# A change to a kernel

A Trainium2 kernel in raw Bass. Each change is traced through the code before it is run; then its result is given, and at the end why.

## The inputs

The reference program's inputs, by name, type and shape:

~~~text
r_user_rep: float32 [512, 512]
r_indices: int32 [512, 50]
L0_rec_item_embeddings: float32 [12500, 512]
L0_rec_W_fuse: float32 [1024, 512]
L0_rec_b_fuse: float32 [512]
L0_rec_W_proj: float32 [512, 12500]
L0_rec_b_proj: float32 [12500]
~~~

## The kernel

This version passes the check below. Parts that the changes do not touch are left out, as marked.

~~~python
from contextlib import ExitStack
import concourse.bass as bass
from concourse import mybir
P = 128
F32 = mybir.dt.float32
F32R = mybir.dt.float32r
I32 = mybir.dt.int32
ALU = mybir.AluOpType
ACT = mybir.ActivationFunctionType
AX_X = mybir.AxisListType.X
TILES = 4
HK = 4
CHUNK = 500
RESIDENT = 8
ROUNDS = 8
UNITS = 7
SLOTS = (11, 11, 17, 17)
LISTING = 2
LISTED = 7
SORTED = 24
RING = 9
USES = tuple(n + (t < LISTING) for t, n in enumerate(SLOTS))
START = tuple(sum(USES[:t]) for t in range(TILES))
HOME_AT = (2, 2, 2, 2)
LAPS_AT = (8, 8, 7, 7)
DVE_FIRST = 7
PE_FIRST = SLOTS[0] - DVE_FIRST
PE_LAST = 0
AHEAD = 5
TURN_EVERY = RESIDENT + 1
HOME_AFTER = (0, 7, 6, 6)
FAR = 1024.0
OUT_SLOTS = 3
BIAS_SLOTS = 8
LO_ROW = 32
def retrieval_scores(nc, user_t_in, indices, table, w_fuse, b_fuse, last_item, w_proj, b_proj, out):
    H, B = user_t_in.shape
    K = indices.shape[1] // TILES
    V = table.shape[0]
    CHUNKS = V // CHUNK
    LAST = V - 1
    COLUMNS = SORTED + K
    assert B == TILES * P and H == HK * P and V % CHUNK == 0 and CHUNKS == RESIDENT + 1 + 2 * ROUNDS
    assert max(SLOTS) + 2 < SORTED < K and AHEAD + 2 * (RESIDENT - 2) == SLOTS[-1] and SLOTS[0] + 2 + LISTED <= SORTED
    user_dram = user_t_in.rearrange("(k p) n -> k p n", p=P)
    wf_dram = w_fuse.rearrange("(s k p) n -> s p k n", s=2, p=P)
    bp_dram = b_proj.rearrange("(a v) -> a v", a=1)
    out_dram = out.rearrange("(t p) v -> t p v", p=P)
    out_pairs = out.rearrange("(q s p) v -> s p q v", q=2, s=2, p=P)
    with ExitStack() as ctx:
        def sb(name, shape, dt=F32):
            return ctx.enter_context(nc.sbuf_tensor(name, shape, dt))
        def sem(name):
            return ctx.enter_context(nc.semaphore(name))
        w_hi = sb("w_hi", [P, 2 * UNITS, 2, CHUNK], F32R)
        w_lo = sb("w_lo", [P, 2 * UNITS, 2, CHUNK], F32R)
        w_raw = sb("w_raw", [P, 2, HK, CHUNK])
        f_hi = sb("f_hi", [P, TILES, HK, P], F32R)
# ... lines 59 to 66 left out
        out_sb = sb("out_sb", [P, OUT_SLOTS, CHUNK])
# ... lines 68 to 82 left out
        listing = sb("listing", [P, LISTING, LISTED, 2])
        list_row = sb("list_row", [P, LISTING], I32)
        list_token = sb("list_token", [P, LISTING])
# ... lines 86 to 88 left out
        with ExitStack() as first:
            def fb(name, shape, dt=F32):
                return first.enter_context(nc.sbuf_tensor(name, shape, dt))
# ... lines 92 to 109 left out
        pair_bias = [[t[:, j, 0:CHUNK] for j in range(2)] for t in (
            s_sum[:, :, :].rearrange("p (a b) n -> p a (b n)", a=2), odd_bias)]
        pair_out = [part_out[:, 0, :, :], part_out[:, 1, :, :], out_sb[:, 0:2, :]]
        pairs_ps = [ctx.enter_context(nc.psum_tensor(f"pair{i}", [P, 2, 512], F32)) for i in range(4)]
        banks = [pairs_ps[i // 2][:, i % 2, :] for i in range(8)]
        idx = out_sb[:, 0, 0:TILES * K].bitcast(I32)
        key = out_sb[:, 0, TILES * K:2 * TILES * K]
        flags = out_sb[:, 1, 0:TILES * K]
        bias_rows = total[:, 0:CHUNK]
        bias_split = f_lo[:, TILES - 1, :, :].rearrange("p k n -> p (k n)")[:, 0:CHUNK]
        bias_pick = f_hi[:, TILES - 1, 0, 0:RESIDENT]
        kept = [ret_t[:, k, :] for k in range(HK)] + [out_sb[:, 2, j * P:(j + 1) * P] for j in range(2)]
        places = out_sb[:, 2, 2 * P:3 * P]
        scratch = part_out[:, :, :, :].rearrange("p a b n -> p (a b n)")
        spots = scratch[:, 0:LISTING * LISTED * P].rearrange("p (t j m) -> p t j m", t=LISTING, j=LISTED)
        later = scratch[:, (LISTING * LISTED) * P:(LISTING * LISTED + 1) * P]
        places_i = ring[:, RING - 1, 0:P].bitcast(I32)
        token = listing[:, 0, 0, 1:2]
        fused_ps = banks[0:HK]
        total_ps = banks[4]
        wide_ps = banks[5:8]
        first_ps = wide_ps[2]
        offset_ps = wide_ps[0][:, 0:2 * LISTING]
        list_ps = wide_ps[1][:, 0:2 * LISTING]
        single_ps = banks[0:TILES]
        b_ps, c_ps = pairs_ps[0], pairs_ps[1]
        a_ps = pairs_ps[2:4]
        first_idx_landed = sem("first_idx_landed")
        idx_landed = sem("idx_landed")
        user_landed = [sem(f"user_landed{k}") for k in range(HK)]
        wf_user_landed = [sem(f"wf_user_landed{k}") for k in range(HK)]
        wf_ret_landed = sem("wf_ret_landed")
        last_landed = sem("last_landed")
        bf_landed = sem("bf_landed")
        bias_rows_landed = sem("bias_rows_landed")
        bias_hi_ready = sem("bias_hi_ready")
        bias_lo_ready = sem("bias_lo_ready")
        w_landed = [[sem(f"w_landed{e}_{h}") for h in range(2)] for e in range(4)]
        bias_landed = [sem(f"bias_landed{s}") for s in range(BIAS_SLOTS)]
        out_stored = [sem(f"out_stored{s}") for s in range(OUT_SLOTS)]
# ... lines 150 to 155 left out
        spots_ready = sem("spots_ready")
        packed = sem("packed")
        listed = sem("listed")
        list_kept = sem("list_kept")
        padded = sem("padded")
        zeroed = sem("zeroed")
        total_zeroed = sem("total_zeroed")
        ident_ready = sem("ident_ready")
        dve_step = sem("dve_step")
# ... lines 165 to 210 left out
        def raw_of(c):
            return c % 4
        def raw_uses(c):
            return c // 4 + 1
        def chunk_unit(of, c, k):
            if c % RESIDENT == 0:
                return (w0_hi, w0_lo)[of][:, k:k + 2, :]
            return (w_hi, w_lo)[of][:, 2 * (c - 1) + k // 2, :, :]
        def chunk_rows(of, c, k):
            if c % RESIDENT == 0:
                return (w0_hi, w0_lo)[of][:, k, :]
            return (w_hi, w_lo)[of][:, 2 * (c - 1) + k // 2, k % 2, :]
        def pair_chunk(i, j):
            return RESIDENT + 1 + 2 * i + j
        def pair_raw(i, j):
            return (2 + j) if i % 2 else (1 - j)
        def b_block(i, k, j):
            return raws[pair_raw(i, j)][:, 2 * k:2 * k + 2, :]
        def unit(of, i, u):
            return (w_hi, w_lo)[of][:, UNITS * (i % 2) + u, :, :]
        B11, T2, B21, T3, T1, T4, B22 = range(UNITS)
        def unit_source(i, u):
            return {B11: b_block(i, 0, 0), B21: b_block(i, 1, 0), B22: b_block(i, 1, 1), T3: b_block(i, 0, 1),
                    T1: t_sums[:, 0, :, :], T2: t_sums[:, 1, :, :], T4: t_sums[:, 1, :, :]}[u]
        def units_made(i, u):
            return UNITS * i + u + 1
        def pair_loads(i):
            return i // 2 + 1
        def static(t):
            return SLOTS[t] + 1
        def place(t, i):
            return (START[t] + i) % RING
        def slot_uses(t, i):
            return (START[t] + i) // RING + 1
        def last_add(t):
            return SLOTS[t] - 1 - PE_LAST if t == 1 else SLOTS[t] - 1
        def adds_done(t, i):
            return (DVE_FIRST if t else 0) + sum(last_add(u) + 1 for u in range(1, t)) + i + 1
        def turn_bank(t):
            return wide_ps[(TURN_EVERY * t - 1) % 3] if t else first_ps
        def group_bank(t, c):
            return wide_ps[(TURN_EVERY * t + c) % 3]
        def group_of(t, c):
            return TILES * c + t if c >= RESIDENT else RESIDENT * t + c
        def wait_evacuated(engine, g):
            if g < RESIDENT:
                engine.wait_ge(first_evacuated, g + 1)
            else:
                engine.wait_ge(evacuated, g - RESIDENT + 1)
        block = ctx.enter_context(nc.Block())
        @block.sync
        def _(sp):
            def load_chunk(c):
                for h in range(2):
                    if c >= 4:
                        sp.wait_ge(lo_ready, 2 * (c - 4) + h + 1)
                    sp.dma_start(raws[raw_of(c)][:, 2 * h:2 * h + 2, :], w_proj[c, :, 2 * h:2 * h + 2, :])\
                      .then_inc(w_landed[raw_of(c)][h], 16)
            def load_bias(c):
                sp.dma_start(bias[:, c % BIAS_SLOTS:c % BIAS_SLOTS + 1, 0:CHUNK],
                             bp_dram[:, c * CHUNK:(c + 1) * CHUNK].unsqueeze(1).to_broadcast([P, 1, CHUNK]))\
                  .then_inc(bias_landed[c % BIAS_SLOTS], 16)
            def store(t, c):
                g = group_of(t, c)
                wait_evacuated(sp, g)
                sp.dma_start(out_dram[t, :, c * CHUNK:(c + 1) * CHUNK], out_sb[:, g % OUT_SLOTS, :])\
                  .then_inc(out_stored[g % OUT_SLOTS], 16)
            sp.dma_start(idx[:, 0:K], indices[:, 0:K]).then_inc(first_idx_landed, 16)
            for k in range(HK):
                sp.dma_start(wf_user[:, k, :], wf_dram[0, :, k, :]).then_inc(wf_user_landed[k], 16)
                if k == 0:
                    sp.dma_start(idx[:, K:TILES * K], indices[:, K:TILES * K]).then_inc(idx_landed, 16)
            sp.dma_start(last_rows[:], last_item.to_broadcast([P, H])).then_inc(last_landed, 16)
            load_chunk(0)
            sp.wait_ge(total_zeroed, 1)
# ... lines 286 to 301 left out
            def load_block(i, k, j):
                sp.dma_start(b_block(i, k, j), w_proj[pair_chunk(i, j), :, 2 * k:2 * k + 2, :])\
                  .then_inc(pair_landed[pair_raw(i, j)][k], 16)
            def load_pair(i):
                for j in range(2):
                    for k in range(2):
                        load_block(i, k, j)
            def load_pair_bias(i):
                for j in range(2):
                    c = pair_chunk(i, j)
                    sp.dma_start(pair_bias[i % 2][j].unsqueeze(1),
                                 bp_dram[:, c * CHUNK:(c + 1) * CHUNK].unsqueeze(1).to_broadcast([P, 1, CHUNK]))\
                      .then_inc(pair_bias_landed[i % 2][j], 16)
            def store_pair(i, n):
                e = 4 * i + n
                half, j = ((0, 0), (1, 1), (1, 0), (0, 1))[n]
                c = pair_chunk(i, j)
                sp.wait_ge(pair_evacuated, e + 1)
                sp.dma_start(out_pairs[half, :, :, c * CHUNK:(c + 1) * CHUNK], pair_out[e % OUT_SLOTS])\
                  .then_inc(pair_stored[e % OUT_SLOTS], 16)
# ... lines 322 to 373 left out
        def _(pool):
# ... lines 375 to 377 left out
            nc.gpsimd.iota(places_i, pattern=[[1, P]], base=1, channel_multiplier=0).then_inc(numbered, 1)
            nc.gpsimd.iota(list_row[:, 0:1], pattern=[[0, 1]], base=1, channel_multiplier=1).then_inc(numbered, 1)
            pool.wait_ge(zeroed, 1)
            nc.gpsimd.affine_select(out=ident[:], in_=ident[:], compare_op=ALU.not_equal, fill=1.0, base=0,
                                    pattern=[[-1, P]], channel_multiplier=1).then_inc(ident_ready, 1)
            def gather(to, column, **how):
                return nc.gpsimd.indirect_dma_start(
                    out=to, out_offset=None, in_=table,
                    in_offset=bass.IndirectOffsetOnAxis(ap=column, axis=0), **how)
            def place_free(t, i):
# ... lines 388 to 394 left out
                elif u == 0 and j >= DVE_FIRST:
                    pool.wait_ge(slot_summed, j - DVE_FIRST + 1)
                elif j > last_add(u):
                    pool.wait_ge(late_summed, j - last_add(u))
                else:
                    pool.wait_ge(added, adds_done(u, j))
            def gather_home(t):
                if t:
                    pool.wait_ge(home_added, t)
                gather(home[:], rows[:, t, 0:1]).then_inc(home_landed[t], 16)
            def more_laps(t):
                if t == 0:
                    pool.wait_ge(laps_ready, 1)
                pool.wait_ge(rest_ready, t + 1)
                laps = pool.value_load(laps_i[0:1, t:t + 1], min_val=2, max_val=COLUMNS - SLOTS[t])
                with pool.Fori(1, laps) as lap:
                    pool.wait_ge(lap_row_set[t], lap)
                    pool.wait_ge(home_landed[t], lap * 16)
                    pool.sem_inc(lap_ready, 1)
                    gather(home[:], lap_row[:, t:t + 1], compute_op=ALU.add).then_inc(home_landed[t], 16)
            for t in range(TILES):
                for i in range(USES[t]):
# ... lines 417 to 424 left out
                    if i == SLOTS[t]:
                        pool.wait_ge(listed, t + 1)
                    place_free(t, i)
                    skip = {} if t == 0 and i < RING else {"bounds_check": LAST - 1, "oob_is_err": False}
# ... lines 429 to 431 left out
        def _(act):
            for k in range(HK):
                act.dma_start(user_t[:, k, :], user_dram[k]).then_inc(user_landed[k], 16)
            def split_hi(c, halves=(0, 1)):
                for h in halves:
                    act.wait_ge(w_landed[raw_of(c)][h], 16 * raw_uses(c))
                    if c >= RESIDENT and h == 0:
                        act.wait_ge(projected, group_of(TILES - 1, c - RESIDENT) + 1)
                    nc.scalar.copy(chunk_unit(0, c, 2 * h), raws[raw_of(c)][:, 2 * h:2 * h + 2, :])\
                      .then_inc(hi_ready, 1)
            def keep(i):
                nc.scalar.activation(kept[i], ident[:], ACT.Copy, scale=mask[:, 0, DVE_FIRST + i + 1:DVE_FIRST + i + 2])\
                  .then_inc(kept_ready, 1)
            def mean(t):
                act.wait_ge(ret_turned, t + 1)
                if t:
                    act.wait_ge(fused, HK * t)
                for k in range(HK):
                    nc.scalar.mul(ret_t[:, k, :], turn_bank(t)[:, k * P:(k + 1) * P], 1.0 / K).then_inc(ret_ready, 1)
            def fused_hi(t, parts=range(HK)):
                for n in parts:
                    act.wait_ge(fused, HK * t + n + 1)
                    nc.scalar.activation(f_hi[:, t, n, :], fused_ps[n][:, t * P:(t + 1) * P], ACT.Identity,
                                         bias=bf_col[:, n:n + 1]).then_inc(f_hi_ready, 1)
            def keep_last(j):
                act.wait_ge(mask_ready, 2)
                act.wait_ge(fused, HK)
                nc.scalar.activation(ret_t[:, j, :], ident[:], ACT.Copy,
                                     scale=mask[:, 1, last_add(1) + j + 2:last_add(1) + j + 3]).then_inc(kept_ready, 1)
            def evacuate_first(c):
                act.wait_ge(projected, c + 1)
                if c >= OUT_SLOTS:
                    act.wait_ge(out_stored[c % OUT_SLOTS], 16 * (c // OUT_SLOTS))
                nc.scalar.copy(out_sb[:, c % OUT_SLOTS, :], group_bank(0, c)[:, 0:CHUNK]).then_inc(first_evacuated, 1)
            def store_first(c):
                act.wait_ge(first_evacuated, c + 1)
                act.dma_start(out_dram[0, :, c * CHUNK:(c + 1) * CHUNK], out_sb[:, c % OUT_SLOTS, :])\
                  .then_inc(out_stored[c % OUT_SLOTS], 16)
            act.wait_ge(ident_ready, 1)
            act.wait_ge(mask_ready, 1)
            for i in range(PE_FIRST):
                keep(i)
            nc.scalar.copy(bias_pick, ident[:, 0:RESIDENT]).then_inc(bias_hi_ready, 1)
            act.wait_ge(bias_hi_ready, 1)
            nc.scalar.copy(bias_pick[LO_ROW:LO_ROW + RESIDENT, :],
                           ident[LO_ROW:LO_ROW + RESIDENT, LO_ROW:LO_ROW + RESIDENT]).then_inc(bias_hi_ready, 1)
            act.wait_ge(bias_rows_landed, 32)
            nc.scalar.copy(bias_split, bias_rows).then_inc(bias_hi_ready, 1)
            act.wait_ge(packed, LISTING)
            split_hi(0)
            split_hi(1)
            mean(0)
            split_hi(2, (0,))
            act.wait_ge(bf_landed, 16)
            fused_hi(0)
            split_hi(2, (1,))
            split_hi(3)
            for c in range(RESIDENT):
                if c == RESIDENT - 1:
                    mean(1)
                evacuate_first(c)
# ... lines 493 to 495 left out
                if c < 2:
                    split_hi(4, (c,))
                elif c == 2:
                    split_hi(5)
                elif c < 5:
                    split_hi(6, (c - 3,))
                elif c < 7:
                    split_hi(7, (c - 5,))
            fused_hi(1)
# ... lines 505 to 507 left out
            def s_hi_of(q):
                act.wait_ge(s_summed, q + 1)
                nc.scalar.copy(s_hi[:, q, :, :, :].rearrange("p a k n -> p (a k n)"),
                               s_sum[:, :, :].rearrange("p a n -> p (a n)")).then_inc(s_hi_ready, 1)
            def unit_hi_of(i, u):
# ... lines 513 to 520 left out
                elif i == 1:
                    act.wait_ge(projected, group_of(TILES - 1, 1 + (UNITS + u) // 2) + 1)
                elif u in (B21,):
                    act.wait_ge(c_done, i - 1)
# ... lines 525 to 529 left out
            def keep_sum(i, n):
                act.wait_ge(a_done, 4 * i + n + 1)
                if n == 1 and i:
                    act.wait_ge(pair_evacuated, 4 * (i - 1) + 4)
                elif n == 2:
                    act.wait_ge(pair_evacuated, 4 * i + 1)
                elif n == 0 and i:
                    act.wait_ge(pair_evacuated, 4 * (i - 1) + 2)
                nc.scalar.copy(kept_sums[n % 2], a_ps[i % 2][:, :, 0:CHUNK]).then_inc(sum_kept, 1)
            def seed_b(i):
                act.wait_ge(pair_bias_landed[i % 2][1], 16 * (i // 2 + 1))
                if i:
                    act.wait_ge(pair_evacuated, 4 * (i - 1) + 4)
                else:
                    act.wait_ge(evacuated, TILES * RESIDENT - RESIDENT + 2)
                nc.scalar.copy(b_ps[:, :, 0:CHUNK], pair_bias[i % 2][1].unsqueeze(1).to_broadcast([P, 2, CHUNK]))\
                  .then_inc(b_seeded, 1)
            def seed_c(i):
                act.wait_ge(pair_bias_landed[i % 2][0], 16 * (i // 2 + 1))
                if i:
                    act.wait_ge(pair_evacuated, 4 * (i - 1) + 1)
                else:
                    act.wait_ge(evacuated, TILES * RESIDENT - RESIDENT + 4)
                nc.scalar.copy(c_ps[:, :, 0:CHUNK], pair_bias[i % 2][0].unsqueeze(1).to_broadcast([P, 2, CHUNK]))\
                  .then_inc(c_seeded, 1)
# ... lines 555 to 588 left out
        def _(dve):
            steps = [0]
            def then(instruction):
                steps[0] += 1
                instruction.then_inc(dve_step, 1)
                dve.wait_ge(dve_step, steps[0])
            def keys(a, b):
                here, raw = key[:, a:b], idx[:, a:b]
                then(nc.vector.tensor_scalar(here, raw, 0.0, float(V), ALU.is_lt, ALU.mult))
                then(nc.vector.scalar_tensor_tensor(here, raw, float(LAST), here, ALU.min, ALU.add))
                then(nc.vector.tensor_scalar(here, here, 0.0, -1.0, ALU.max, ALU.mult))
            def number():
                dve.wait_ge(numbered, 1)
                then(nc.vector.tensor_copy(places, places_i))
                dve.wait_ge(numbered, 2)
                then(nc.vector.tensor_copy(listing[:, :, :, 1].rearrange("p t j -> p (t j)"),
                                           list_row[:, 0:1].to_broadcast([P, LISTING * LISTED])))
                nc.vector.tensor_scalar(ones[:], token, 0.0, None, ALU.is_gt).then_inc(places_ready, 1)
                nc.vector.tensor_scalar(later, places, token, None, ALU.is_gt).then_inc(places_ready, 1)
            def key_of(t):
                return key[:, t * K:(t + 1) * K] if t < LISTING else rows[:, t, SORTED:COLUMNS].bitcast(F32)
            def sort(t):
                src = key_of(t)
                for n in range(SORTED // 8):
                    top = key_sorted[:, 8 * n:8 * n + 8]
                    then(nc.vector.max(top, src))
                    if t == 0:
                        nc.vector.tensor_scalar(rows[:, t, 8 * n:8 * n + 8], top, -1.0, None, ALU.mult)\
                          .then_inc(rows_ready, 1)
                    rest = key_left[:, n % 2, :]
                    then(nc.vector.match_replace(out=rest, in_to_replace=top, in_values=src, imm_value=-float(LAST)))
                    src = rest
                if t:
                    nc.vector.tensor_scalar(rows[:, t, 0:SORTED], key_sorted[:], -1.0, None, ALU.mult)\
                      .then_inc(rows_ready, 1)
                nc.vector.tensor_scalar(mask[:, t, :], key_sorted[:], -float(LAST), None, ALU.is_gt)\
                  .then_inc(mask_ready, 1)
                nc.vector.tensor_scalar(lap_row[:, t:t + 1], key_sorted[:, static(t):static(t) + 1], -1.0, None, ALU.mult)\
                  .then_inc(lap_row_set[t], 1)
                if t < LISTING:
                    then(nc.vector.tensor_scalar(listing[:, t, :, 0], key_sorted[:, static(t) + 1:static(t) + 1 + LISTED],
                                                 float(LAST), None, ALU.add))
                nc.vector.tensor_scalar(rows[:, t, SORTED:COLUMNS], src, -1.0, None, ALU.mult)\
                  .then_inc(rest_ready, 1)
                dve.wait_ge(mask_ready, t + 1)
                dve.wait_ge(rows_ready, SORTED // 8 + t)
                dve.wait_ge(rest_ready, t + 1)
            def count():
                then(nc.vector.tensor_scalar(flags, key[:], -float(LAST), None, ALU.is_gt))
                then(nc.vector.tensor_reduce(n_inner[:], flags.rearrange("p (t k) -> p t k", k=K), AX_X, ALU.add))
                nc.vector.tensor_scalar(extras[:], n_inner[:, 0:LISTING], -float(static(0) + 1), 0.0, ALU.add, ALU.max)\
                  .then_inc(counted, 1)
                then(nc.vector.tensor_copy(rows[:, LISTING:TILES, SORTED:COLUMNS].bitcast(F32),
                                           key[:, LISTING * K:TILES * K].rearrange("p (t k) -> p t k", k=K)))
            def count_columns():
                first, rest = most[:, 0:LISTING], most[:, LISTING:TILES]
                base = static(TILES - 1) + 1
                dve.wait_ge(counts_moved, 1)
                then(nc.vector.tensor_reduce(most[:], first_ps[:, :].rearrange("a (t p) -> a t p", p=P), AX_X, ALU.max))
                nc.vector.tensor_scalar(over[:, 0, LISTING:TILES], rest, base + 0.5, float(SORTED - base),
                                        ALU.is_gt, ALU.mult)
                then(nc.vector.tensor_scalar(over[:, 0, 0:LISTING], first, static(0) + 1 + LISTED + 0.5, None, ALU.is_gt))
                nc.vector.tensor_scalar(over[:, 1, LISTING:TILES], rest, SORTED + 0.5, float(K), ALU.is_gt, ALU.mult)
                then(nc.vector.scalar_tensor_tensor(too_many[:], offset_ps[:, LISTING:2 * LISTING], P + 0.5,
                                                    over[:, 0, 0:LISTING], ALU.is_gt, ALU.max))
                nc.vector.scalar_tensor_tensor(offset[:], too_many[:], FAR, offset_ps[:, 0:LISTING], ALU.mult, ALU.add)
                nc.vector.tensor_scalar(first, too_many[:], float(COLUMNS - static(0) - 1), float(static(0) + 1),
                                        ALU.mult, ALU.add)
                then(nc.vector.scalar_tensor_tensor(rest, over[:, 0, LISTING:TILES], float(base),
                                                    over[:, 1, LISTING:TILES], ALU.add, ALU.add))
                nc.vector.tensor_scalar(laps_i[:, 0:LISTING], most[0:1, 0:LISTING], float(SLOTS[0]), None, ALU.subtract)\
                  .then_inc(laps_ready, 1)
                nc.vector.tensor_scalar(laps_i[:, LISTING:TILES], most[0:1, LISTING:TILES], float(SLOTS[-1]), None,
                                        ALU.subtract).then_inc(laps_ready, 1)
            def count_left():
                then(nc.vector.tensor_tensor(taken[:, 1, :], n_inner[:], most[:], ALU.min))
                then(nc.vector.tensor_scalar(taken[:, 0, :], n_inner[:], 1.0, None, ALU.max))
                for a, b in ((0, LISTING), (LISTING, TILES)):
                    m = nc.vector.scalar_tensor_tensor(taken[:, 1, a:b], taken[:, 1, a:b], float(static(a)),
                                                       taken[:, 0, a:b], ALU.max, ALU.subtract)
                then(m)
                nc.vector.scalar_tensor_tensor(n_left[:], taken[:, 1, :], float(K), most[:], ALU.add, ALU.subtract)\
                  .then_inc(n_left_ready, 1)
                dve.wait_ge(n_left_ready, 1)
                dve.wait_ge(last_landed, 16)
            def list_spots(t):
                then(nc.vector.scalar_tensor_tensor(spot[:, t, :], places[:, 0:LISTED], offset[:, t:t + 1],
                                                    mask[:, t, static(t) + 1:static(t) + 1 + LISTED], ALU.add, ALU.mult))
                nc.vector.tensor_tensor(spots[:, t, :, :], places.unsqueeze(1).to_broadcast([P, LISTED, P]),
                                        spot[:, t, :].unsqueeze(2).to_broadcast([P, LISTED, P]), ALU.is_equal)\
                  .then_inc(spots_ready, 1)
            def list_rows(t):
                dve.wait_ge(packed, t + 1)
                nc.vector.tensor_scalar(list_row[:, t:t + 1], list_ps[:, 2 * t:2 * t + 1], -1.0, float(LAST),
                                        ALU.mult, ALU.add).then_inc(listed, 1)
                then(nc.vector.tensor_copy(list_token[:, t:t + 1], list_ps[:, 2 * t + 1:2 * t + 2]))
            def list_taken(t):
                if t:
                    dve.wait_ge(fused, HK)
                nc.vector.tensor_scalar(ret_t[:, PE_LAST, :] if t else kept[PE_FIRST], places, list_token[:, t:t + 1],
                                        None, ALU.is_equal).then_inc(list_kept, 1)
            def add(t, i):
                here = ring[:, place(t, i), :]
                dve.wait_ge(slot_landed[place(t, i)], 16 * slot_uses(t, i))
                if t == 0 and i == 0:
                    nc.vector.tensor_scalar(total_ps[:], here, mask[:, 0, 1:2], None, ALU.mult).then_inc(added, 1)
                    return
                if i == 0:
                    dve.wait_ge(last_added, t + 1)
                elif t and i == HOME_AFTER[t] + 1:
                    dve.wait_ge(home_added, t + 1)
                else:
                    dve.wait_ge(added, adds_done(t, i - 1))
                if i == last_add(t):
                    dve.wait_ge(ret_turned, t)
                nc.vector.scalar_tensor_tensor(total[:] if i == last_add(t) else total_ps[:], here,
                                               mask[:, t, i + 1:i + 2], total_ps[:], ALU.mult, ALU.add).then_inc(added, 1)
            def add_last(t):
                share = n_left[:, t:t + 1]
                if t == 0:
                    dve.wait_ge(added, adds_done(0, DVE_FIRST - 1))
                    nc.vector.scalar_tensor_tensor(total_ps[:], last_rows[:], share, total_ps[:], ALU.mult, ALU.add)\
                      .then_inc(last_added, 1)
                    return
                if t == 1:
                    dve.wait_ge(home_added, 1)
                else:
                    dve.wait_ge(added, adds_done(t - 1, last_add(t - 1)))
                nc.vector.tensor_scalar(total_ps[:], last_rows[:], share, None, ALU.mult).then_inc(last_added, 1)
            def add_home(t):
                if t == 0:
                    dve.wait_ge(padded, 1)
                laps = dve.value_load(laps_i[0:1, t:t + 1], min_val=2, max_val=COLUMNS - SLOTS[t])
                if t == 0:
                    dve.wait_ge(last_added, 1)
                else:
                    dve.wait_ge(added, adds_done(t, HOME_AFTER[t]))
                with dve.Fori(1, laps) as lap:
                    dve.wait_ge(home_landed[t], lap * 16 + 16)
                    nc.vector.tensor_copy(lap_row[:, t:t + 1], rows[:, t, bass.ds(lap + static(t), 1)])\
                      .then_inc(lap_row_set[t], 1)
                dve.wait_ge(home_landed[t], laps * 16)
                nc.vector.tensor_tensor(total_ps[:] if t else total[:], total_ps[:], home[:], ALU.add).then_inc(home_added, 1)
            def split_lo(c, halves=(0, 1)):
                for h in halves:
                    dve.wait_ge(hi_ready, 2 * c + h + 1)
                    raw, hi, lo = raws[raw_of(c)], chunk_unit(0, c, 2 * h), chunk_unit(1, c, 2 * h)
                    step = 1 if c < RESIDENT else 2
                    for k in range(0, 2, step):
                        m = nc.vector.tensor_tensor(lo[:, k:k + step, :], raw[:, 2 * h + k:2 * h + k + step, :],
                                                    hi[:, k:k + step, :].bitcast(F32), ALU.subtract)
                    m.then_inc(lo_ready, 1)
            def bias_lo():
                dve.wait_ge(bias_hi_ready, 3)
                nc.vector.tensor_tensor(bias_split[LO_ROW:LO_ROW + RESIDENT, :], bias_rows[LO_ROW:LO_ROW + RESIDENT, :],
                                        bias_split[LO_ROW:LO_ROW + RESIDENT, :].bitcast(F32), ALU.subtract)\
                  .then_inc(bias_lo_ready, 1)
            def fused_lo(t, parts=range(HK)):
                for n in parts:
                    dve.wait_ge(f_hi_ready, HK * t + n + 1)
                    nc.vector.scalar_tensor_tensor(f_lo[:, t, n, :], fused_ps[n][:, t * P:(t + 1) * P],
                                                   bf_col[:, n:n + 1], f_hi[:, t, n, :].bitcast(F32),
                                                   ALU.add, ALU.subtract).then_inc(f_ready, 1)
            def evacuate(t, c):
# ... lines 753 to 760 left out
                else:
                    ps, row = single_ps[t], one_bias[:, 0:CHUNK]
                    if t == 0:
                        dve.wait_ge(one_bias_landed, 16)
                nc.vector.tensor_tensor(out_sb[:, g % OUT_SLOTS, :], ps[:, 0:CHUNK], row, ALU.add).then_inc(evacuated, 1)
            def add_pair(t, i):
                add(t, i)
                add(t, i + 1)
# ... lines 769 to 785 left out
            def s_lo_of(q):
                dve.wait_ge(s_hi_ready, q + 1)
                nc.vector.tensor_tensor(s_lo[:, q, :, :, :].rearrange("p a k n -> p (a k n)"),
                                        s_sum[:, :, :].rearrange("p a n -> p (a n)"),
                                        s_hi[:, q, :, :, :].rearrange("p a k n -> p (a k n)").bitcast(F32),
                                        ALU.subtract).then_inc(s_lo_ready, 1)
# ... lines 792 to 812 left out
            def unit_lo_of(i, u):
                dve.wait_ge(unit_hi, units_made(i, u))
                nc.vector.tensor_tensor(unit(1, i, u), unit_source(i, u), unit(0, i, u).bitcast(F32), ALU.subtract)\
                  .then_inc(unit_lo, 1)
            def evacuate_pair(i, n):
                e = 4 * i + n
                if n == 0:
                    dve.wait_ge(c_done, i + 1)
                    dve.wait_ge(sum_kept, 3 * i + 1)
                    ps, with_it = c_ps, kept_sums[0]
                elif n == 1:
                    dve.wait_ge(b_done, 2 * i + 1)
                    dve.wait_ge(sum_kept, 3 * i + 3)
                    ps, with_it = b_ps, kept_sums[0]
                elif n == 2:
                    dve.wait_ge(a_done, 4 * i + 4)
                    ps, with_it = a_ps[i % 2], pair_bias[i % 2][0].unsqueeze(1).to_broadcast([P, 2, CHUNK])
                else:
                    dve.wait_ge(b_done, 2 * i + 2)
                    ps, with_it = b_ps, kept_sums[1]
                if e >= OUT_SLOTS:
                    dve.wait_ge(pair_stored[e % OUT_SLOTS], 16 * (e // OUT_SLOTS))
                elif e == 2:
                    for s in range(2):
                        dve.wait_ge(out_stored[s], 16 * len(range(s, TILES * (RESIDENT + 1), OUT_SLOTS)))
                nc.vector.tensor_tensor(pair_out[e % OUT_SLOTS], ps[:, :, 0:CHUNK], with_it, ALU.add)\
                  .then_inc(pair_evacuated, 1)
            number()
            dve.wait_ge(first_idx_landed, 16)
            keys(0, K)
            sort(0)
            dve.wait_ge(idx_landed, 16)
            keys(K, TILES * K)
            count()
            sort(1)
            sort(2)
            count_columns()
            list_spots(0)
            for i in range(4):
                add(0, i)
            list_rows(0)
            list_taken(0)
            list_spots(1)
            for i in range(4, DVE_FIRST):
                add(0, i)
            bias_lo()
            count_left()
            add_last(0)
            dve.wait_ge(laps_ready, 2)
            add_home(0)
            split_lo(0)
            list_rows(1)
            split_lo(1)
            fused_lo(0, (0,))
            add_last(1)
            fused_lo(0, (1,))
            add(1, 0)
            fused_lo(0, (2, 3))
            add(1, 1)
            list_taken(1)
            split_lo(2)
            add(1, 2)
            add(1, 3)
            split_lo(3)
            add(1, 4)
            add(1, 5)
            split_lo(4)
            add(1, 6)
            add(1, 7)
            split_lo(5)
            add_home(1)
            split_lo(6)
            for i in range(8, last_add(1) + 1):
                add(1, i)
            split_lo(7)
            for t in range(TILES):
                for c in range(RESIDENT):
                    if t + 1 < TILES and t and c < RESIDENT - 2:
# ... lines 891 to 894 left out
                    if t == 1 and c == 1:
                        sort(3)
                    if t + 2 < TILES and c >= RESIDENT - 2:
                        if c == RESIDENT - 2:
# ... lines 899 to 969 left out
        def _(pe):
            def user_part(k):
                pe.wait_ge(user_landed[k], 16)
                pe.wait_ge(wf_user_landed[k], 16)
                for n in range(HK):
                    m = nc.tensor.matmul(fused_ps[n][:, :], wf_user[:, k, n * P:(n + 1) * P], user_t[:, k, :],
                                         start=(k == 0), stop=(k == HK - 1))
                return m
            def sum_in(rows_in, taken, first=False, last=False, ps=first_ps):
                for k in range(HK):
                    m = nc.tensor.matmul(ps[:, k * P:(k + 1) * P], rows_in[:, k * P:(k + 1) * P], taken,
                                         start=(first and k == 0), stop=last, skip_group_check=True)
                return m
            def turn_slots():
                wait_evacuated(pe, group_of(0, RESIDENT - 3))
                for j in range(PE_LAST + 1):
                    i = last_add(1) + 1 + j
                    if j < PE_LAST:
                        pe.wait_ge(kept_ready, PE_FIRST + j + 1)
                    else:
                        pe.wait_ge(list_kept, 2)
                    pe.wait_ge(slot_landed[place(1, i)], 16 * slot_uses(1, i))
                    sum_in(ring[:, place(1, i), :], ret_t[:, j, :], first=(j == 0), ps=turn_bank(1)).then_inc(late_summed, 1)
            def turn_sum(t):
                if t == 1:
                    pe.wait_ge(added, adds_done(1, last_add(1)))
                    sum_in(total[:], ident[:], last=True, ps=turn_bank(1)).then_inc(ret_turned, 1)
                    return
                wait_evacuated(pe, group_of(t - 1, RESIDENT - 3))
                pe.wait_ge(added, adds_done(t, last_add(t)))
                for k in range(HK):
                    m = nc.tensor.transpose(turn_bank(t)[:, k * P:(k + 1) * P], total[:, k * P:(k + 1) * P], ident[:])
                m.then_inc(ret_turned, 1)
            def fuse(t):
                if t == 0:
                    pe.wait_ge(wf_ret_landed, 16)
                for n in range(HK):
                    for k in range(HK):
                        if n == 0:
                            pe.wait_ge(ret_ready, HK * t + k + 1)
                        m = nc.tensor.matmul(fused_ps[n][:, t * P:(t + 1) * P], wf_ret[:, k, n * P:(n + 1) * P],
                                             ret_t[:, k, :], start=False, stop=(k == HK - 1), skip_group_check=True)
                    m.then_inc(fused, 1)
            def project(t, c, ps, first=False, halfway=None, begun=False):
                for k in range(HK):
# ... lines 1015 to 1021 left out
                    for f, w, begin in ((f_hi, hi, k == 0 and not begun), (f_hi, lo, False), (f_lo, hi, False)):
                        m = nc.tensor.matmul(ps[:, 0:CHUNK], f[:, t, k, :], w, start=begin,
                                             stop=(f is f_lo and k == HK - 1))
                m.then_inc(projected, 1)
            def project_resident(t, c, halfway=None):
                g = group_of(t, c)
                if t and c < 2:
                    wait_evacuated(pe, g - 2)
                elif g >= 3:
                    wait_evacuated(pe, g - 3)
                if g == 0:
                    pe.wait_ge(bias_lo_ready, 1)
                    pe.wait_ge(listed, LISTING)
                if t == 0:
                    nc.tensor.matmul(group_bank(t, c)[:, 0:CHUNK],
                                     bias_pick[:, c:c + 1].to_broadcast([P, P]),
                                     bias_split, start=True, stop=False)
                project(t, c, group_bank(t, c), first=(c == 0), halfway=halfway, begun=(t == 0))
            def sum_slot(i):
                if i < SLOTS[0]:
                    pe.wait_ge(kept_ready, i - DVE_FIRST + 1)
                else:
                    pe.wait_ge(list_kept, 1)
                pe.wait_ge(slot_landed[place(0, i)], 16 * slot_uses(0, i))
                return sum_in(ring[:, place(0, i), :], kept[i - DVE_FIRST], first=(i == DVE_FIRST), last=(i == SLOTS[0]))
            def pack_list(t):
                pe.wait_ge(spots_ready, t + 1)
                for j in range(LISTED):
                    m = nc.tensor.matmul(list_ps[:, 2 * t:2 * t + 2], spots[:, t, j, :], listing[:, t, j, :],
                                         start=(j == 0), stop=(j == LISTED - 1), skip_group_check=True)
                m.then_inc(packed, 1)
            user_part(0)
            pe.wait_ge(ident_ready, 1)
            pe.wait_ge(counted, 1)
            for t in range(TILES):
                nc.tensor.matmul(first_ps[:, t * P:(t + 1) * P], n_inner[:, t:t + 1].to_broadcast([P, P]), ident[:],
                                 start=True, stop=True)
            pe.wait_ge(places_ready, 2)
            nc.tensor.matmul(offset_ps[:, 0:LISTING], later, extras[:], start=True, stop=True)
            nc.tensor.matmul(offset_ps[:, LISTING:2 * LISTING], ones[:, 0:1].to_broadcast([P, P]), extras[:],
                             start=True, stop=True).then_inc(counts_moved, 1)
            user_part(1)
            user_part(2)
            pack_list(0)
            user_part(3).then_inc(user_fused, 1)
            pack_list(1)
            pe.wait_ge(laps_ready, 2)
            for i in range(DVE_FIRST, USES[0]):
                if i == SLOTS[0]:
                    pe.wait_ge(home_added, 1)
                    sum_in(total[:], ident[:])
                m = sum_slot(i)
                m.then_inc(slot_summed if i < SLOTS[0] else ret_turned, 1)
            fuse(0)
            for t in range(TILES):
                for c in range(RESIDENT):
                    halfway = t + 1 if c == RESIDENT - 1 and t + 1 < TILES else None
                    if halfway == 1:
# ... lines 1080 to 1085 left out
            def block_product(i, u, ps, rows_of, start=False, stop=False, pairs=range(2)):
                pe.wait_ge(unit_lo, units_made(i, u))
                for q in pairs:
                    for k in range(2):
                        f, f_rest = rows_of(q, k)
                        hi, lo = unit(0, i, u)[:, k, :], unit(1, i, u)[:, k, :]
                        nc.tensor.matmul(ps[:, q, 0:CHUNK], f, hi, start=start and k == 0, stop=False,
                                         skip_group_check=True)
                        nc.tensor.matmul(ps[:, q, 0:CHUNK], f, lo, start=False, stop=False, skip_group_check=True)
                        m = nc.tensor.matmul(ps[:, q, 0:CHUNK], f_rest, hi, start=False, stop=stop and k == 1,
                                             skip_group_check=True)
                return m
            def f_rows(half, k0):
                return lambda q, k: (f_hi[:, 2 * q + half, k0 + k, :], f_lo[:, 2 * q + half, k0 + k, :])
            def s_rows(n):
                return lambda q, k: (s_hi[:, q, n, k, :], s_lo[:, q, n, k, :])
            pe.wait_ge(evacuated, TILES * RESIDENT - RESIDENT)
            for i in range(ROUNDS):
                a = a_ps[i % 2]
                if i >= 2:
                    pe.wait_ge(pair_evacuated, 4 * (i - 2) + 3)
                block_product(i, B11, a, f_rows(0, 0), start=True).then_inc(a_done, 1)
                if i:
                    pe.wait_ge(pair_evacuated, 4 * (i - 1) + 2)
                    block_product(i - 1, B22, b_ps, s_rows(3), stop=True).then_inc(b_done, 1)
                else:
                    project(TILES - 1, RESIDENT, single_ps[TILES - 1])
# ... lines 1113 to 1115 left out
                pe.wait_ge(c_seeded, i + 1)
                block_product(i, B21, c_ps, f_rows(0, 2), stop=True).then_inc(c_done, 1)
                pe.wait_ge(sum_kept, 3 * i + 2)
                block_product(i, T3, a, s_rows(2)).then_inc(a_done, 1)
                pe.wait_ge(b_seeded, i + 1)
                block_product(i, T1, b_ps, s_rows(0)).then_inc(b_done, 1)
                pe.wait_ge(sum_kept, 3 * i + 3)
                block_product(i, T4, a, f_rows(1, 2), stop=True).then_inc(a_done, 1)
            pe.wait_ge(pair_evacuated, 4 * (ROUNDS - 1) + 2)
            for q in range(2):
                block_product(ROUNDS - 1, B22, b_ps, s_rows(3), stop=True, pairs=(q,)).then_inc(last_done, 1)
def kernel(**inputs):
    import numpy as np
# ... lines 1129 to 1145 left out
    for name, a in laid.items():
        arrays[name] = np.ascontiguousarray(a)
        args.append(nc.dram_tensor(name, a.shape, mybir.dt.from_np(a.dtype), kind="ExternalInput").ap())
    shape = (user.shape[0], w_proj.shape[1])
    args.append(nc.dram_tensor("logits", shape, F32, kind="ExternalOutput").ap())
# ... lines 1151 to 1154 left out
~~~

## The check

Each version is built for the chip and then run in the instruction-level simulator with its race detector on. The run must end, and the outputs must be finite and agree with the reference within bounds. A version can fail by a data race, a semaphore race, a deadlock, NaN or inf, wrong values, a read of memory that it has not written, or a refusal by the build. The simulator fills memory that was never written with NaN and refuses most reads of bytes that still belong to an earlier tile. The race detector takes semaphore waits and drains, with what follows from them, as order. Queue order serves between TensorE's matmuls and transposes, except in the row-tile case below; on another engine it does not order a compute instruction's write after an earlier compute instruction's read, whatever the distance. It also counts as data races, when nothing orders them, two engines on one PSUM bank and 32-partition quadrant, reads included; two matmuls from different row tiles of one tiling mode into one bank and quadrant; and two Pool instructions in which different Q7 cores both read or both write the same 16 partitions, the cores being counted from each operand's start partition. A wait on an engine's compute instruction covers its earlier compute instructions. Most reads of SBUF or PSUM bytes last written under another tensor's name are refused, padding included.

## Change 1, to the kernel above

~~~diff
--- before.py
+++ after.py
@@ -33,6 +33,7 @@
 OUT_SLOTS = 3
 BIAS_SLOTS = 8
 LO_ROW = 32
+WARM = 13
 def retrieval_scores(nc, user_t_in, indices, table, w_fuse, b_fuse, last_item, w_proj, b_proj, out):
     H, B = user_t_in.shape
     K = indices.shape[1] // TILES
@@ -121,8 +122,10 @@
         kept = [ret_t[:, k, :] for k in range(HK)] + [out_sb[:, 2, j * P:(j + 1) * P] for j in range(2)]
         places = out_sb[:, 2, 2 * P:3 * P]
         scratch = part_out[:, :, :, :].rearrange("p a b n -> p (a b n)")
-        spots = scratch[:, 0:LISTING * LISTED * P].rearrange("p (t j m) -> p t j m", t=LISTING, j=LISTED)
-        later = scratch[:, (LISTING * LISTED) * P:(LISTING * LISTED + 1) * P]
+        warm = w_hi[:, 2 * UNITS - 1, :, :].rearrange("p k n -> p (k n)")
+        spots = [flat[:, 0:LISTED * P].rearrange("p (j m) -> p j m", j=LISTED) for flat in (
+            scratch, out_sb[:, 0:2, :].rearrange("p a n -> p (a n)"))]
+        later = scratch[:, LISTED * P:(LISTED + 1) * P]
         places_i = ring[:, RING - 1, 0:P].bitcast(I32)
         token = listing[:, 0, 0, 1:2]
         fused_ps = banks[0:HK]
@@ -130,10 +133,11 @@
         wide_ps = banks[5:8]
         first_ps = wide_ps[2]
         offset_ps = wide_ps[0][:, 0:2 * LISTING]
-        list_ps = wide_ps[1][:, 0:2 * LISTING]
+        list_ps = [wide_ps[1 + t][:, 0:2] for t in range(LISTING)]
         single_ps = banks[0:TILES]
         b_ps, c_ps = pairs_ps[0], pairs_ps[1]
         a_ps = pairs_ps[2:4]
+        warm_ready = sem("warm_ready")
         first_idx_landed = sem("first_idx_landed")
         idx_landed = sem("idx_landed")
         user_landed = [sem(f"user_landed{k}") for k in range(HK)]
@@ -460,6 +464,8 @@
                                      scale=mask[:, 1, last_add(1) + j + 2:last_add(1) + j + 3]).then_inc(kept_ready, 1)
             def evacuate_first(c):
                 act.wait_ge(projected, c + 1)
+                if c == 0:
+                    act.wait_ge(packed, LISTING)
                 if c >= OUT_SLOTS:
                     act.wait_ge(out_stored[c % OUT_SLOTS], 16 * (c // OUT_SLOTS))
                 nc.scalar.copy(out_sb[:, c % OUT_SLOTS, :], group_bank(0, c)[:, 0:CHUNK]).then_inc(first_evacuated, 1)
@@ -477,7 +483,7 @@
                            ident[LO_ROW:LO_ROW + RESIDENT, LO_ROW:LO_ROW + RESIDENT]).then_inc(bias_hi_ready, 1)
             act.wait_ge(bias_rows_landed, 32)
             nc.scalar.copy(bias_split, bias_rows).then_inc(bias_hi_ready, 1)
-            act.wait_ge(packed, LISTING)
+            act.wait_ge(packed, 1)
             split_hi(0)
             split_hi(1)
             mean(0)
@@ -674,14 +680,14 @@
             def list_spots(t):
                 then(nc.vector.scalar_tensor_tensor(spot[:, t, :], places[:, 0:LISTED], offset[:, t:t + 1],
                                                     mask[:, t, static(t) + 1:static(t) + 1 + LISTED], ALU.add, ALU.mult))
-                nc.vector.tensor_tensor(spots[:, t, :, :], places.unsqueeze(1).to_broadcast([P, LISTED, P]),
+                nc.vector.tensor_tensor(spots[t], places.unsqueeze(1).to_broadcast([P, LISTED, P]),
                                         spot[:, t, :].unsqueeze(2).to_broadcast([P, LISTED, P]), ALU.is_equal)\
                   .then_inc(spots_ready, 1)
             def list_rows(t):
                 dve.wait_ge(packed, t + 1)
-                nc.vector.tensor_scalar(list_row[:, t:t + 1], list_ps[:, 2 * t:2 * t + 1], -1.0, float(LAST),
+                nc.vector.tensor_scalar(list_row[:, t:t + 1], list_ps[t][:, 0:1], -1.0, float(LAST),
                                         ALU.mult, ALU.add).then_inc(listed, 1)
-                then(nc.vector.tensor_copy(list_token[:, t:t + 1], list_ps[:, 2 * t + 1:2 * t + 2]))
+                then(nc.vector.tensor_copy(list_token[:, t:t + 1], list_ps[t][:, 1:2]))
             def list_taken(t):
                 if t:
                     dve.wait_ge(fused, HK)
@@ -721,6 +727,7 @@
                 laps = dve.value_load(laps_i[0:1, t:t + 1], min_val=2, max_val=COLUMNS - SLOTS[t])
                 if t == 0:
                     dve.wait_ge(last_added, 1)
+                    dve.wait_ge(bias_lo_ready, 1)
                 else:
                     dve.wait_ge(added, adds_done(t, HOME_AFTER[t]))
                 with dve.Fori(1, laps) as lap:
@@ -837,6 +844,7 @@
                         dve.wait_ge(out_stored[s], 16 * len(range(s, TILES * (RESIDENT + 1), OUT_SLOTS)))
                 nc.vector.tensor_tensor(pair_out[e % OUT_SLOTS], ps[:, :, 0:CHUNK], with_it, ALU.add)\
                   .then_inc(pair_evacuated, 1)
+            nc.vector.memset(warm[:, 0:2 * P].bitcast(F32), 1.0).then_inc(warm_ready, 1)
             number()
             dve.wait_ge(first_idx_landed, 16)
             keys(0, K)
@@ -845,23 +853,19 @@
             keys(K, TILES * K)
             count()
             sort(1)
-            sort(2)
             count_columns()
             list_spots(0)
-            for i in range(4):
+            for i in range(DVE_FIRST):
                 add(0, i)
             list_rows(0)
             list_taken(0)
-            list_spots(1)
-            for i in range(4, DVE_FIRST):
-                add(0, i)
-            bias_lo()
             count_left()
             add_last(0)
+            bias_lo()
             dve.wait_ge(laps_ready, 2)
             add_home(0)
             split_lo(0)
-            list_rows(1)
+            list_spots(1)
             split_lo(1)
             fused_lo(0, (0,))
             add_last(1)
@@ -869,12 +873,15 @@
             add(1, 0)
             fused_lo(0, (2, 3))
             add(1, 1)
+            split_lo(2, (0,))
+            list_rows(1)
             list_taken(1)
-            split_lo(2)
+            split_lo(2, (1,))
             add(1, 2)
             add(1, 3)
             split_lo(3)
             add(1, 4)
+            sort(2)
             add(1, 5)
             split_lo(4)
             add(1, 6)
@@ -1031,6 +1038,10 @@
                     wait_evacuated(pe, g - 3)
                 if g == 0:
                     pe.wait_ge(bias_lo_ready, 1)
+                    pe.wait_ge(listed, 1)
+                elif g == 1:
+                    pack_list(1)
+                elif g == 2:
                     pe.wait_ge(listed, LISTING)
                 if t == 0:
                     nc.tensor.matmul(group_bank(t, c)[:, 0:CHUNK],
@@ -1047,9 +1058,12 @@
             def pack_list(t):
                 pe.wait_ge(spots_ready, t + 1)
                 for j in range(LISTED):
-                    m = nc.tensor.matmul(list_ps[:, 2 * t:2 * t + 2], spots[:, t, j, :], listing[:, t, j, :],
+                    m = nc.tensor.matmul(list_ps[t], spots[t][:, j, :], listing[:, t, j, :],
                                          start=(j == 0), stop=(j == LISTED - 1), skip_group_check=True)
                 m.then_inc(packed, 1)
+            pe.wait_ge(warm_ready, 1)
+            for x in range(WARM):
+                nc.tensor.matmul(total_ps[:, 0:2 * P], warm[:, 0:P], warm[:, 0:2 * P], start=True, stop=True)
             user_part(0)
             pe.wait_ge(ident_ready, 1)
             pe.wait_ge(counted, 1)
@@ -1064,7 +1078,6 @@
             user_part(2)
             pack_list(0)
             user_part(3).then_inc(user_fused, 1)
-            pack_list(1)
             pe.wait_ge(laps_ready, 2)
             for i in range(DVE_FIRST, USES[0]):
                 if i == SLOTS[0]:
~~~

### Trace

1. Hunks in order:
- `WARM = 13` is new.
- `warm` names unit 13 of `w_hi`. `spots` becomes two views, in `part_out` and in `out_sb` slots 0 and 1. `later` moves to columns 896:1024 of `scratch`.
- `list_ps` becomes two views, `wide_ps[1][:, 0:2]` and `wide_ps[2][:, 0:2]`. Semaphore `warm_ready` is new.
- `evacuate_first(0)` also waits `packed` 2. The ACT preamble waits `packed` 1 in place of 2.
- `list_spots` and `list_rows` use the new views.
- `add_home(0)` waits `bias_lo_ready`.
- DVE gains a memset. It also runs `sort(2)`, `bias_lo`, `list_spots(1)` and `list_rows(1)` later, and splits `split_lo(2)`.
- PE: g 0 waits `listed` 1, g 1 runs `pack_list(1)`, g 2 waits `listed` 2. 13 warm matmuls come first, and the early `pack_list(1)` is removed.

2. Warm operands. The memset writes 256 columns of unit 13 through an F32 bitcast of `w_hi`, and PE waits `warm_ready` 1. Reads `warm[:, 0:P]` and `warm[:, 0:2 * P]` lie inside those columns, under the same tensor name. The output is `total_ps[:, 0:256]`, 1 KiB of bank 4. Stationary is 128 wide and moving 256, both legal sizes. Whether the builder objects to F32R bytes made by a bitcast memset is not something the Trainium skill says; this stays a small build risk.

3. Who next touches those bytes? Unit 13 is 2*(7-1)+1, so chunk 7, half 1, written by `split_hi(7, (1,))` after `evacuate_first(6)` with `projected` 7. That wait covers the warm matmuls and, through `warm_ready`, the memset. Bank 4 is next written by `add(0, 0)`, after DVE waited `counts_moved`, which PE raises after the warm matmuls. That add overwrites and does not accumulate. No hazard.

4. `spots[1]` covers 896 of the 1000 columns of `out_sb` slots 0 and 1, over `idx`, `key` and `flags`. Is `key` still needed by `sort(2)`? `key_of(2)` reads `rows[:, t, SORTED:COLUMNS]`, copied in `count()` inside `then`. Sorts 0 and 1 read `key` through `then`-ed instructions, so the overwrite follows them. Slot 2, with `kept[4]` and `places`, is untouched.

5. Does ACT overwrite `spots[1]` while PE reads it? `evacuate_first(0)` writes slot 0 after `packed` 2. `evacuate_first(1)` writes slot 1 after `projected` 2, which PE reaches after `pack_list(1)`. Both are ordered. `places`, in slot 2, is last read by `list_taken(1)`. `evacuate_first(2)` waits `projected` 3, and chunk 2's second low half is made by `split_lo(2, (1,))`, after `list_taken(1)`. The wait of `project` on it is among its left-out lines.

6. `bias_lo` now comes after the adds. It reads `total`, which `add_home(0)` writes at its end; the new `dve.wait_ge(bias_lo_ready, 1)` orders that. `bias_lo` waits `bias_hi_ready` 3, raised by ACT before any wait on later work, so no cycle arises there.

7. Could the late `pack_list(1)` deadlock? PE reaches g 1 after project(0,0), needing low halves 1 and 2 and the tile-0 fused parts; DVE issues `split_lo(0)`, `list_spots(1)` and all `fused_lo(0)` before `list_rows(1)`. The matching `fused_hi(0)` precedes any ACT evacuation. `pack_list(1)` needs `spots_ready` 2, already issued by DVE. `list_rows(1)` waits `packed` 2, then raises `listed` 2. Pool's `listed` 2 wait guards only tile 1, slot 11, while DVE has needed only tile 1's slots 0 and 1 by then. No cycle is seen.

8. `sort(2)` after `add(1, 4)`: its last waits are `mask_ready` 3, `rows_ready` 5 and `rest_ready` 3, and its own increments after sorts 0 and 1 bring those: rows 3+1+1=5. Counts agree. `add(1, 5)` still waits its own previous add.

9. Banks for `list_ps`. `list_ps[0]` is in `wide_ps[1]`, read by `list_rows(0)`. The next PE write there is g 1, after project(0,0), whose low parts come from DVE instructions later than `list_rows(0)`. It also has `add_home(0)` behind `ret_turned` and `fuse(0)`: `home_added` 1 is waited by PE, and `list_rows(0)` is earlier on DVE. Ordered.

10. `list_ps[1]` is in `wide_ps[2]`, which is also `first_ps`. `mean(0)` read it last; `fuse(0)` waits `ret_ready` 4 before PE reaches g 1, so `pack_list(1)` is ordered after that read.

11. Next PE writer of `wide_ps[2]` after `pack_list(1)`: `group_bank(0, 2)` is index (0+2)%3 = 2, the same bank. For g 2, `project_resident` has no evacuation wait, since t is 0 and g is below 3. It runs `pe.wait_ge(listed, LISTING)`, then at once, because t is 0, the bias matmul with `start=True` into `[:, 0:500]`.

12. Does `listed` 2 cover every read of `list_ps[1]`? `list_rows(1)` makes two reads: the `tensor_scalar` on `list_ps[t][:, 0:1]` raises `listed`, and only afterwards comes `then(nc.vector.tensor_copy(list_token[:, t:t + 1], list_ps[t][:, 1:2]))`. The copy raises `dve_step`, which PE does not wait on here. A wait on the first read covers earlier DVE instructions, not this later one.

13. Could another wait close it? Before the bias matmul PE has passed project(0,1). Chunk 1 needs low halves 3 and 4, made by `split_lo(1)`, well before `list_rows(1)`. Tile-0 f parts come from `fused_lo(0)`, also earlier. Half 6, the first low half after the copy, concerns chunk 2 and so `project(0, 2, ...)`, which follows the bias matmul. In the version before, `list_ps` was in `wide_ps[1]` and `list_rows(1)` preceded `fused_lo(0)`, which project(0,0) consumes, so the copy was covered; issuing `list_rows(1)` after `fused_lo(0)` takes that cover away.

14. So the VectorE copy reads column 1 of bank 7 while TensorE may write columns 0 to 499 of it. The Trainium skill's PSUM page says that a TensorE write and a VectorE read on one bank and quadrant at once raise a collision; the detector counts it. If the matmul lands first, `list_token` would also be wrong.

15. Forecast: the unordered pair of steps 11 to 14 is present on every schedule, since no printed wait joins the copy to the bias matmul. The wrong token is a timing consequence, and the F32R memset is only an unproved build risk. A data race on PSUM bank 7 is the expected first failure.

Verdict before the run: it fails with a data race (chance of passing: 7 in 100).

### Result

The version failed with a data race.

~~~text
PsumBankConflict: PSUM bank conflict (core 0): PE WRITE(pair3) and the earlier DVE READ(pair3) both use PSUM bank 7, partitions 0-31, and nothing orders them: the earlier instruction is DVE instruction #91 and engine PE is only synchronized with DVE instructions through #90.
Prior Instruction I-1292 : DVE TensorCopy out=[dt.float32@list_token_set+1:[[2, 128], [1, 1]]] in=[dt.float32@pair3_set+513:[[1024, 128], [1, 1]]]  update:S[dve_step]++1
Current Instruction I-2223 :  PE Matmult wait:S[listed]>=2 out=[dt.float32@pair3_set+512:[[1024, 128], [1, 500]]] in=[dt.float32r@f_lo_set+1536:[[2048, 128], [1, 500]], dt.float32r@f_hi_set+1538:[[2048, 128], [0, 128]]] start_tensor_calc=True stop_tensor_calc=False tile_size=(128, 128) tile_position=(0, 0) 
~~~

## Trying a fix

Steps 12 and 13 found this fault. DVE instruction #91 is the `list_token` copy from `list_ps[1]`; `listed` 2 covers DVE only through #90, the `tensor_scalar`. The g 2 bias matmul therefore races on bank 7. The last bank read must raise `listed`; reordering `list_rows` serves both tiles.

~~~diff
--- before.py
+++ after.py
@@ -686,7 +686,7 @@
             def list_rows(t):
                 dve.wait_ge(packed, t + 1)
+                then(nc.vector.tensor_copy(list_token[:, t:t + 1], list_ps[t][:, 1:2]))
                 nc.vector.tensor_scalar(list_row[:, t:t + 1], list_ps[t][:, 0:1], -1.0, float(LAST),
                                         ALU.mult, ALU.add).then_inc(listed, 1)
-                then(nc.vector.tensor_copy(list_token[:, t:t + 1], list_ps[t][:, 1:2]))
             def list_taken(t):
                 if t:
~~~

The token copy now completes before the `tensor_scalar` that raises `listed`, so both bank reads precede g 2's bias matmul. `list_taken` still finds its token ready, and Pool still waits for `list_row`. No count or space changes, and the copy needs only `packed`, so no cycle arises. The remaining risk is a hidden fault from the late `sort(2)` or the `out_sb` overlay, whose neighbours include left-out lines. Chance of passing: 88 in 100.

The patched version passed the check.

The run confirms that this order removes the conflict and hides no second fault in the simulator; the patched version was not run on a chip. It cures the fault. "The last bank read must raise `listed`" is too strong: a PE wait on a later DVE increment would also do. Pool's `listed` waits now include the copy too. The same edit reorders `list_rows(0)`, which had no fault: PE waits `home_added` 1, raised after that copy, before it writes the bank again.

## Why change 1 failed

The check gives the rule: a wait on an engine's compute instruction covers its earlier compute instructions, not later ones.

In the first kernel both lists sat in one bank, next written at g 1, and `list_rows(1)` stood before `fused_lo(0)`, whose output `project(0, 0, ...)` reads. The wait in `project` is left out, so this cover is likely.

A chip is exposed too. The overlap on silicon was not run.

The trace in hindsight. Steps 11 to 13 decided it, and they hold: the semaphore marks the first of two reads, and low half 6 is the first made after the copy. Recounted, `split_lo(2, (0,))` makes half 5 before `list_rows(1)`, and `split_lo(2, (1,))` makes half 6.

Steps 5, 7 and 13, and the first ground of step 9, lean on waits of `project` that are left out; step 5 says so. Step 9's wait on `home_added` is printed and is enough by itself. The run settles step 2's doubt, since the F32R `warm` was built and simulated. The patched version passes, which answers step 7's deadlock question for the simulator. Step 14's wrong `list_token` would be a consequence of the same race, which the patch removes, not a second fault.

To carry over. When a semaphore wait is to guard the reuse of a PSUM bank, as after a change that moves a buffer to another bank, check that an increment waited for before the reuse sits on the reading engine's last read of the bank or on a later compute instruction or drain of that engine, not only on the first of two reads.
